# A change to a kernel

A Trainium2 kernel in raw Bass. Each change is traced through the code before it is run; then its result is given, and at the end why.

## The inputs

From the reference program:

~~~python
kernel_name = 'mk_gnn_ffn_d4_gnn_r8_fc1d30'
~~~

The reference program's inputs, by name, type and shape:

~~~text
x: float32 [512, 512]
src: int32 [8704]
dst: int32 [8704]
edge_attr_2: float32 [8704, 2]
edge_weight: float32 [8704]
L0_gnn_Wq: float32 [512, 512]
L0_gnn_bq: float32 [512]
L0_gnn_Wk: float32 [512, 512]
L0_gnn_bk: float32 [512]
L0_gnn_Wv: float32 [512, 512]
L0_gnn_bv: float32 [512]
L0_gnn_Wo: float32 [512, 512]
L0_gnn_bo: float32 [512]
L0_ffn_ln1_g: float32 [512]
L0_ffn_ln1_b: float32 [512]
L0_ffn_Wq: float32 [512, 512]
L0_ffn_bq: float32 [512]
L0_ffn_Wk: float32 [512, 512]
L0_ffn_bk: float32 [512]
L0_ffn_Wv: float32 [512, 512]
L0_ffn_bv: float32 [512]
L0_ffn_Wo: float32 [512, 512]
L0_ffn_bo: float32 [512]
L0_ffn_gate_W: float32 [512, 8]
L0_ffn_gate_b: float32 [8]
L0_ffn_W1: float32 [8, 512, 2048]
L0_ffn_b1: float32 [8, 2048]
L0_ffn_W2: float32 [8, 2048, 512]
L0_ffn_b2: float32 [8, 512]
L1_gnn_Wl: float32 [3, 512, 512]
L1_gnn_bl: float32 [3, 512]
L1_gnn_Wr: float32 [3, 512, 512]
L1_gnn_br: float32 [3, 512]
L1_gnn_We: float32 [3, 2, 512]
L1_gnn_att: float32 [3, 512]
L1_gnn_b_out: float32 [3, 512]
L1_gnn_gamma: float32 [3, 512]
L1_gnn_beta: float32 [3, 512]
L1_ffn_ln_g: float32 [512]
L1_ffn_ln_b: float32 [512]
L1_ffn_attn_w: float32 [512, 512]
L1_ffn_attn_b: float32 [512]
L1_ffn_gate_w: float32 [8, 512]
L1_ffn_fc1_w: float32 [8, 2048, 512]
L1_ffn_fc1_b: float32 [8, 2048]
L1_ffn_fc2_w: float32 [8, 512, 2048]
L1_ffn_fc2_b: float32 [8, 512]
L1_ffn_next_w: float32 [512, 512]
L1_ffn_next_b: float32 [512]
L2_gnn_weight: float32 [512, 512]
L2_gnn_bias: float32 [512]
L2_ffn_gate_w: float32 [512, 16]
L2_ffn_w1: float32 [16, 512, 256]
L2_ffn_b1: float32 [16, 256]
L2_ffn_w2: float32 [16, 256, 512]
L2_ffn_b2: float32 [16, 512]
L2_ffn_sw1: float32 [512, 256]
L2_ffn_sb1: float32 [256]
L2_ffn_sw2: float32 [256, 512]
L2_ffn_sb2: float32 [512]
L3_gnn_gate_W: float32 [512, 4]
L3_gnn_gate_b: float32 [4]
L3_gnn_Wl: float32 [4, 2, 512, 512]
L3_gnn_bl: float32 [4, 2, 512]
L3_gnn_Wr: float32 [4, 2, 512, 512]
L3_ffn_router_w: float32 [8, 512]
L3_ffn_w_gate: float32 [8, 512, 1024]
L3_ffn_w_up: float32 [8, 512, 1024]
L3_ffn_w_down: float32 [8, 1024, 512]
~~~

## The kernel

This version passes the check below. Parts that the changes do not touch are left out, as marked.

~~~python
from contextlib import ExitStack
import concourse.bass as bass
import numpy as np
from concourse import mybir
F32 = mybir.dt.float32
F16 = mybir.dt.float16
BF16 = mybir.dt.bfloat16
I32 = mybir.dt.int32
U32 = mybir.dt.uint32
F32R = mybir.dt.float32r
ALU = mybir.AluOpType
ACT = mybir.ActivationFunctionType
AX = mybir.AxisListType
P = 128
N = 512
D = 512
T = N // P
EDGES = 8704
ET = EDGES // P
EB = ET + T
EA = EB + T
# ... lines 22 to 24 left out
EXPERTS = 8
NEG = -1e30
EPS = 1e-5
FAR = 2.0 ** 50
# ... lines 29 to 36 left out
class Ticker:
    def __init__(self, sem):
        self.sem, self.base = sem, 0
    def at(self, n):
        return self.base + n
# ... lines 42 to 47 left out
    def link(self, ins):
        self.n += 1
        ins.then_inc(self.t.sem, 1)
        self.eng.wait_ge(self.t.sem, self.t.at(self.n) + self.loop)
# ... lines 52 to 57 left out
def bcast(v, n=P):
    return v.rearrange("(a d) -> a d", a=1).to_broadcast([n, v.shape[0]])
def sb(c, k, name, shape, dt=F32, side=None):
    k.uid += 1
    return c.enter_context(k.nc.sbuf_tensor(f"{name}_{k.uid}", shape, dt, side=side))
# ... lines 63 to 71 left out
    for ticker, n in pairs:
# ... lines 73 to 129 left out
        ch = Chain(v, k.dve_step)
# ... lines 131 to 210 left out
def split3(v, ch, parts, value, rest):
    ch.link(v.tensor_copy(parts[0], value))
    ch.link(v.tensor_tensor(rest, value, parts[0], ALU.subtract))
    ch.link(v.tensor_copy(parts[1], rest))
    ch.link(v.tensor_tensor(rest, rest, parts[1], ALU.subtract))
    return v.tensor_copy(parts[2], rest)
# ... lines 217 to 220 left out
class Adjacency:
# ... lines 222 to 229 left out
    def run(self, edges, early):
        k = self.k
        with ExitStack() as c:
            parts = sb(c, k, "parts", [P, ET, 7], BF16)
            rest = sb(c, k, "rest", [P, ET, 2])
            oh_s, oh_d = [[sb(c, k, n, [P, N], BF16) for _ in range(self.AHEAD)] for n in ("oh_s", "oh_d")]
            stats, mv = sb(c, k, "stats", [P, T, 6]), sb(c, k, "mv", [P, T, 2])
# ... lines 237 to 361 left out
def layernorm(k, x, rows, cols, gain=None, relu=False, early=None, gain_loaded=None):
    nc = k.nc
    with ExitStack() as c:
        stats = sb(c, k, "stats", [P, T, 6])
# ... lines 366 to 420 left out
    def __init__(self, k, c, x, rows, cols, gain=None, gain_loaded=None):
        self.k, self.x, self.rows, self.cols, self.gain, self.gain_loaded = k, x, rows, cols, gain, gain_loaded
        self.stats, self.root, self.normed, self.turned, self.cols_v, self.cols_a = signals(
            c, k, "norm_stats", "norm_root", "normed_rows", "norm_turned", "norm_cols_v", "norm_cols_a")
        self.st, self.mv, self.rstd = sb(c, k, "stats", [P, T, 6]), sb(c, k, "mv", [P, T, 2]), sb(c, k, "rstd", [P, T])
    def vector(self, v):
        k, x, rows, mv, rstd, gain = self.k, self.x, self.rows, self.mv, self.rstd, self.gain
        ch = Chain(v, k.dve_step)
# ... lines 429 to 473 left out
def mm_rows(pe, k, bank, cols, w, start=True, stop=True):
# ... lines 475 to 479 left out
def mm_cols(pe, k, bank, w, cols, start=True, stop=True):
# ... lines 481 to 485 left out
def attention(k, w, mask, base, out, more=None, counts=None, edges=None):
# ... lines 487 to 489 left out
    with ExitStack() as c:
        W = [sb(c, k, f"w{j}", [P, T, D]) for j in range(4)]
# ... lines 492 to 494 left out
        E = sb(c, k, "e", [P, 4, 2, N])
# ... lines 496 to 680 left out
class Routing:
    def __init__(self, k, c, cols, gate, bias, width, how, choices):
        self.k, self.cols, self.gate, self.bias, self.width, self.how = k, cols, gate, bias, width, how
# ... lines 684 to 690 left out
        self.at = sb(c, k, "at", [P, T, 8], U32)
# ... lines 692 to 698 left out
    def tensor(self, pe, bank=0):
        k, width = self.k, self.width
        pe.wait_ge(k.gate_loaded.sem, k.gate_loaded.at(32 if self.bias is not None else 16))
# ... lines 702 to 711 left out
        lg, mx, sm, top, at, atf, masks, wt = (self.lg, self.mx, self.sm, self.top, self.at, self.atf, self.masks,
                                               self.wt)
        ch = Chain(v, k.dve_step)
# ... lines 715 to 753 left out
    def scalar(self, a, bank=0):
        k = self.k
        a.wait_ge(k.gate_mm.sem, k.gate_mm.at(1))
        a.activation(self.logits_at[0:self.width, :], k.ps[0:self.width, bank, :], ACT.Copy).then_inc(k.gate_rows.sem, 1)
# ... lines 758 to 765 left out
class RoutedFfn:
    def __init__(self, k, c, r, norm, granules, w, hidden, gated, spread, result, beside=None, spare=None, y=None):
# ... lines 768 to 771 left out
        self.kept = [Ticker(k.c.enter_context(k.nc.semaphore(f"ffn_kept{granules}_{u}"))) for u in range(2)]
# ... lines 773 to 816 left out
    def first_weights(self, sp, g, e):
# ... lines 818 to 821 left out
        for at, ticker in ((0, k.ffn_first[u]), (half, k.ffn_second[u])):
            for q, m in enumerate((w["Wg"], w["Wu"]) if self.gated else (w["W1"],)):
                sp.dma_start(self.W1[u][q][:, :, at:at + half], m[bass.ds(e, 1)].rearrange(
                    "a (k p) n -> p (a k) n", p=P)[:, :, at:at + half]).then_inc(ticker.sem, 16)
# ... lines 826 to 959 left out
    def scalar(self, a):
# ... lines 961 to 964 left out
        def step(g):
# ... lines 966 to 968 left out
            for q in range(quads):
                a.wait_ge(k.ffn_mm.sem, k.ffn_mm.at(quads * g + q + 1))
                if self.gated:
# ... lines 972 to 974 left out
                    if q == quads - 1:
# ... lines 976 to 978 left out
                        a.activation(self.y[u], k.ps[:, 5 + u, :], ACT.Copy).then_inc(k.ffn_y.sem, 1)
# ... lines 980 to 1002 left out
        ch = Chain(v, k.dve_step)
# ... lines 1004 to 1009 left out
        n_e, before = k.ps[:, 2, 0:EXPERTS], k.ones[:, 0:EXPERTS]
# ... lines 1011 to 1032 left out
        ch = Chain(v, k.dve_step)
# ... lines 1034 to 1102 left out
        ch = Chain(v, k.dve_step)
# ... lines 1104 to 1123 left out
    def pool(self, gp):
# ... lines 1125 to 1136 left out
        first = EXPERTS - 1
# ... lines 1138 to 1145 left out
        if self.beside is not None:
            for q in range(self.quads):
                gp.wait_ge(k.ffn_hidden.sem, k.ffn_hidden.at(self.quads * first + q + 1))
# ... lines 1149 to 1151 left out
        last = gp.value_load(self.own_i[0:1, G + 1:G + 2], min_val=first, max_val=G - 1)
# ... lines 1153 to 1155 left out
        self.further(gp, last, first, G - 1, keep, after)
# ... lines 1157 to 1162 left out
    def run(self):
# ... lines 1164 to 1184 left out
        done(*[(t[u], n * halves[u]) for t, n in zip((k.ffn_first, k.ffn_second, k.ffn_third),
                                                      self.counts()) for u in range(2)],
             (self.first_places, 1), *[(x, 1) for x in (self.last_placed, self.last_turned, self.last_cols)],
             (self.last_added, T), (self.summed, 0 if self.out is None else T),
             (k.stored[0], 0 if self.out is None else 16 * T), (k.ffn_tok[0], 16 * (halves[0] - 1)), (k.ffn_tok[1], 16 * halves[1]),
             *[(k.ffn_back[q][t], 16) for q in range(choices) for t in range(T)],
             (k.emptied, 16 * (G - 1)), (k.chosen, 1), (k.ranks, 1), (k.placed_tokens, 1), (k.owned, 1),
             (k.ffn_sent, 16 * T * choices), (k.ffn_turned, G), (k.ffn_cols, G), (k.ffn_mm, quads * G),
             (k.ffn_hidden, quads * G), (k.ffn_out, G), (k.ffn_y, G), (k.ffn_act, quads * G if self.gated else 0))
class Gat:
# ... lines 1195 to 1214 stand in the diff
             "tile_cols", "aggregated")
        self.oht, self.pen = [sb(c, k, n, [P, EA * P], BF16) for n in ("oht", "pen")]
        spare = ahead.spare
        self.eaT = spare[:, 4096:4096 + self.QUADS * P // 2].bitcast(BF16)
        self.we = spare[:, 5312:5312 + 3 * D // 2].bitcast(BF16).rearrange("p (l n) -> p l n", l=3)
        self.pick = sb(c, k, "pick", [P, EA, T])
        self.dst_far = sb(c, k, "dst_far", [P, EA])
# ... lines 1222 to 1228 left out
        self.eac, self.L, self.sdot, self.me = [sb(c, k, n, [P, EA]) for n in ("eac", "L", "sdot", "me")]
# ... lines 1230 to 1234 left out
        room = ahead.room
# ... lines 1236 to 1238 left out
        self.r = [room[:, 4096 + u * D:4096 + (u + 1) * D] for u in range(QUAD)]
        weights = [room[:, 0:3072]] * 2 + [self.oht[:, 0:6144].bitcast(F32)]
        self.os, self.dh, self.dl = [[[w[:, b + u * n // 2:b + (u + 1) * n // 2].bitcast(F16) for u in range(DEEP)]
                                      for w in weights] for b, n in ((0, N), (DEEP * N // 2, P), (DEEP * (N + P) // 2, P))]
        tiles = [room[:, 5120:7168]] * 2 + [self.pen[:, 0:2 * T * N].bitcast(F32)]
        self.A = [[w[:, t * N:(t + 1) * N] for t in range(T)] for w in tiles]
# ... lines 1245 to 1252 stand in the diff
        self.own_f = room[:, 9472:9472 + EA]
        self.w_in, self.w_rest, self.w_br = room[0:72, 9664:9728], room[0:72, 9728:9792], room[0:24, 9888:9952]
        self.w3 = [room[0:72, 9792 + 32 * q:9824 + 32 * q].bitcast(BF16) for q in range(3)]
    def at(self, words, i, width):
        if i < T:
            return width * i
        x, s = words[i // WORD], 2 * (i % WORD) - {P: 0, D: 2}[width]
        return (x >> s if s > 0 else x << -s if s < 0 else x) & (width * (T - 1))
    def words(self, eng, first=0, last=EW):
        return [eng.value_load(self.k.words[0:1, w:w + 1], min_val=0, max_val=P * T ** WORD - 1)
                for w in range(first, last)]
    def layer_in(self, sp, l):
        k = self.k
        for j, m in enumerate(("L1_gnn_Wl", "L1_gnn_Wr")):
            if l:
                done_with = (self.xl_done, self.xr_done)[j]
# ... lines 1269 to 1272 left out
        for dst, m in ((self.bl, k.i["L1_gnn_bl"][l]),
                       (self.b_out, k.i["L1_gnn_b_out"][l]), (self.web[:, 0, :], k.i["L1_gnn_We"][l, 0]),
                       (self.web[:, 1, :], k.i["L1_gnn_We"][l, 1])):
            sp.dma_start(dst, bcast(m)).then_inc(self.vectors.sem, 16)
    def gains_in(self, sp, l):
        k = self.k
        for j, m in enumerate(("L1_gnn_gamma", "L1_gnn_beta")):
            sp.dma_start(self.gain[:, j, :], bcast(k.i[m][l])).then_inc(self.gain_rows.sem, 16)
            if l < self.LAYERS - 1:
                sp.dma_start(self.gain_c[:, j, :], k.i[("gat_gc", "gat_bc")[j]][l]).then_inc(self.gain_cols.sem, 16)
    def sync(self, sp):
        k = self.k
        for to, m in ((self.w_in[0:24, :], "L1_gnn_bl"), (self.w_br, "L1_gnn_br")):
            sp.dma_start(to, k.i[m].rearrange("l (a n) -> (l a) n", n=64)).then_inc(self.we_in.sem, 16)
        sp.dma_start(self.w_in[24:72, :], k.i["L1_gnn_We"].rearrange("l c (a n) -> (l c a) n", n=64)
# ... lines 1288 to 1293 stand in the diff
        sp.wait_ge(self.we_stored.sem, self.we_stored.at(48))
        for g in range(4):
            for j, q in enumerate((0, 1, 0, 2, 0, 1)):
                sp.dma_start(self.we[32 * g + 2 * j:32 * g + 2 * j + 2, :, :],
                             k.we_d[q, 3 * D:9 * D].rearrange("(l c n) -> c l n", l=3, c=2)
                             ).then_inc(self.we_loaded.sem, 16)
            sp.dma_start(self.we[32 * g + 12:32 * g + 15, :, :], k.we_d[:, 0:3 * D].rearrange("q (l n) -> q l n", l=3)
                         ).then_inc(self.we_loaded.sem, 16)
        for l in range(self.LAYERS):
            for t in range(T):
                sp.wait_ge(self.rows_ready.sem, self.rows_ready.at(T * l + t + 1))
                sp.dma_start(k.xl_d[t * P:(t + 1) * P, :], self.XL[:, t, :]).then_inc(self.rows_stored.sem, 16)
# ... lines 1306 to 1311 left out
            if l < self.LAYERS - 1:
                sp.dma_start(self.att, bcast(k.i["L1_gnn_att"][l + 1])).then_inc(self.vectors.sem, 16)
        sp.wait_ge(self.product.sem, self.product.at(EA * self.LAYERS))
        sp.wait_ge(self.linear.sem, self.linear.at(self.QUADS * self.LAYERS))
        self.ahead.first(sp)
    def pool(self, gp):
        k = self.k
        gp.memset(self.eap[:, :, 15:32], 0.0)
        gp.memset(self.eap[:, :, 12:15], 1.0).then_inc(k.pool_step.sem, 1)
        for l in range(self.LAYERS):
# ... lines 1322 to 1327 stand in the diff
                gp.indirect_dma_start(self.G[:, u, :], None, k.xl_d,
                                      bass.IndirectOffsetOnAxis(ap=k.src_i[:, i:i + 1].bitcast(U32), axis=0)
                                      ).then_inc(k.pool_slot[u].sem, 16)
    def landed(self, eng, l, i):
# ... lines 1332 to 1337 left out
    def tensor(self, pe):
        k = self.k
        pe.wait_ge(self.dst_out.sem, self.dst_out.at(1))
        pe.transpose(k.psb[0:EA, 7, 0:P], self.dstb, k.identb[:]).then_inc(self.dst_turned.sem, 1)
# ... lines 1342 to 1349 left out
    def turn_rows(self, pe, l, t):
        k = self.k
        pe.wait_ge(self.normed.sem, self.normed.at(T * l + t + 1))
        if l:
            pe.wait_ge(self.tile_cols.sem, self.tile_cols.at(T * l))
        for f in range(T):
# ... lines 1356 to 1385 stand in the diff
        pe.wait_ge(self.matrix[0].sem, self.matrix[0].at(16 * (l + 1)))
        for t in range(T):
            for f in range(T):
                if t == 0:
                    pe.wait_ge(self.cols.sem, self.cols.at(T * l + f + 1))
# ... lines 1391 to 1404 stand in the diff
                              start=(f == 0), stop=(f == T - 1))
            m.then_inc(self.xr_done.sem, 1)
    def edge_products(self, pe, l):
        k = self.k
        words = self.words(pe)
        pe.wait_ge(self.rows_ready.sem, self.rows_ready.at(T * (l + 1)))
        if l == 0:
            pe.wait_ge(self.we_loaded.sem, self.we_loaded.at(16 * 28))
        for two in range(0, EA, 2):
            for i in (two, two + 1):
# ... lines 1415 to 1422 left out
                pe.matmul(k.ps[:, (i + T) % DEEP, :], self.eaT[32 * g:32 * g + 15, q * P:(q + 1) * P],
# ... lines 1424 to 1492 left out
    def scalar(self, a):
# ... lines 1494 to 1496 left out
        a.wait_ge(self.dst_turned.sem, self.dst_turned.at(1))
        a.activation(self.dstT[0:EA, :], k.psb[0:EA, 7, 0:P], ACT.Copy).then_inc(self.dst_rows.sem, 1)
        for l in range(self.LAYERS):
            if l:
                a.wait_ge(self.gain_cols.sem, self.gain_cols.at(32 * l))
            for f in range(T):
                a.wait_ge(self.turned.sem, self.turned.at(T * l + f + 1))
                if l:
                    m = a.activation(k.NT[:, f, :], k.ps[:, f, :], ACT.Relu, scale=self.gain_c[:, 0, f:f + 1],
                                     bias=self.gain_c[:, 1, f:f + 1])
                else:
                    m = a.activation(k.NT[:, f, :], k.ps[:, f, :], ACT.Copy)
                m.then_inc(self.cols.sem, 1)
            for t in range(T):
# ... lines 1511 to 1527 stand in the diff
            for i in range(EA):
                if i >= DEEP:
                    a.wait_ge(self.added.sem, self.added.at(EA * l + i - DEEP + 1))
                a.activation(self.dh[l][i % DEEP], self.pen[:, i * P:(i + 1) * P], ACT.Relu, scale=-1.0,
                             bias=self.L[:, i:i + 1]).then_inc(self.high.sem, 1)
            a.wait_ge(self.added.sem, self.added.at(EA * (l + 1)))
            for t in range(T):
                a.activation(self.A[l][t], k.ps[:, T + t, :], ACT.Copy, accum_out=self.den[:, t:t + 1]
                             ).then_inc(self.tile_out.sem, 1)
            for t in range(T):
                self.roots(a, l + 1, t)
    def roots(self, a, n, t):
# ... lines 1540 to 1562 stand in the diff
        for t in range(T):
            last = v.bn_stats(self.st[:, t, :], k.X[:, t, :])
        ch.link(last)
        for t in range(T):
            v.bn_aggr(self.mv[:, t, :], self.st[:, t, :]).then_inc(self.stats.sem, 1)
        v.memset(self.XL[:, :, D + 1:ROW], 0.0)
        self.edges.unpack(v, ch)
        v.tensor_copy(self.dstb, k.dst_f[:]).then_inc(self.dst_out.sem, 1)
        for t in range(T):
            self.normalise(v, 0, t, k.X)
        self.tables(v)
        for l in range(self.LAYERS):
            self.biases(v, l)
            self.edge_logits(v, l, self.source_rows(v, l))
            self.edge_weights(v, l)
            self.gather_up(v, l)
        ch.close()
    def normalise(self, v, n, t, rows):
        v.wait_ge(self.root.sem, self.root.at(T * n + t + 1))
        self.ch.link(v.reciprocal(self.rstd[:, t:t + 1], self.rstd[:, t:t + 1]))
        v.tensor_scalar(self.k.N[:, t, :], rows[:, t, :], self.mv[:, t, 0:1], self.rstd[:, t:t + 1],
                        ALU.subtract, ALU.mult).then_inc(self.normed.sem, 1)
    def tables(self, v):
# ... lines 1586 to 1592 stand in the diff
        v.wait_ge(self.we_in.sem, self.we_in.at(48))
        ch.link(v.tensor_tensor(self.w_in[0:24, :], self.w_in[0:24, :], self.w_br, ALU.add))
        split3(v, ch, self.w3, self.w_in, self.w_rest).then_inc(self.we_split.sem, 1)
        ch.link(v.tensor_copy(self.own_f, k.own[:]))
# ... lines 1597 to 1607 stand in the diff
        for q in range(2):
            last = v.scalar_tensor_tensor(self.xr[:, q, :], self.web[:, q, :], 0.2, self.att, ALU.mult, ALU.mult,
                                          accum_out=self.wc[:, q:q + 1])
        ch.link(last)
        v.tensor_scalar(self.att8, self.att, 0.8, None, ALU.mult)
        v.tensor_tensor(self.b_out, self.b_out, self.bl, ALU.add)
        ch.link(v.tensor_scalar(self.eac[:], k.ea[:, :, 0], self.wc[:, 0:1], None, ALU.mult))
        ch.link(v.memset(self.M[:], -NEG))
        ch.link(v.scalar_tensor_tensor(self.eac[:], k.ea[:, :, 1], self.wc[:, 1:2], self.eac[:], ALU.mult, ALU.add))
    def base(self, v, l, step):
        k, ch = self.k, self.ch
        if step == 0:
            v.wait_ge(self.turned.sem, self.turned.at(T * (l + 1)))
            if l:
                v.wait_ge(self.gain_rows.sem, self.gain_rows.at(32 * l))
# ... lines 1623 to 1633 left out
    def source_rows(self, v, l):
        k, ch = self.k, self.ch
# ... lines 1636 to 1644 left out
        for t in range(T):
            bank, parts = k.ps[:, t, :], [self.XP[:, q, t, :] for q in range(2)]
            v.wait_ge(self.xr_done.sem, self.xr_done.at(T * l + t + 1))
# ... lines 1648 to 1652 left out
    def edge_logits(self, v, l, words):
# ... lines 1654 to 1668 left out
        def logits(i):
            v.wait_ge(self.dotted.sem, self.dotted.at(EA * l + i))
            v.wait_ge(self.linear.sem, self.linear.at(self.QUADS * l + i // QUAD))
            v.tensor_tensor(self.L[:, i - QUAD:i], self.part[:], self.sdot[:, i - QUAD:i], ALU.add
                            ).then_inc(self.logit.sem, 1)
        def lowest(i):
            at = self.at(words, i, P)
            v.wait_ge(self.logit.sem, self.logit.at(self.QUADS * l + i // QUAD + 1))
            if l == 0:
                v.wait_ge(self.pens.sem, self.pens.at(i + 1))
# ... lines 1679 to 1704 left out
    def edge_weights(self, v, l):
        k, ch, h = self.k, self.ch, EA // 2
# ... lines 1707 to 1709 left out
        split3(v, ch, [self.mp[:, :, q] for q in range(3)], self.mc[:], self.mrest[:]).then_inc(self.low_parts.sem, 1)
# ... lines 1711 to 1722 left out
        v.tensor_scalar(self.L[:], self.L[:], 0.0, None, ALU.min).then_inc(self.shifted.sem, 1)
# ... lines 1724 to 1727 left out
        v.tensor_copy(self.L[:], self.hi16[:]).then_inc(self.halves.sem, 1)
        ch.link(v.scalar_tensor_tensor(self.me[:], self.me[:], EX_SCALE, self.hi16[:], ALU.mult, ALU.subtract))
        for i in range(EA):
# ... lines 1731 to 1734 left out
            v.tensor_scalar(self.dl[l][i % DEEP], k.ramp[:, 0:P], k.dst_f[:, i:i + 1], self.me[:, i:i + 1],
                            ALU.is_equal, ALU.mult).then_inc(self.chosen.sem, 1)
    def gather_up(self, v, l):
        k, ch = self.k, self.ch
# ... lines 1739 to 1744 left out
        for t in range(T):
# ... lines 1746 to 1749 left out
            v.bn_aggr(self.mv[:, t, :], self.st[:, t, :]).then_inc(self.stats.sem, 1)
# ... lines 1751 to 1753 left out
    def finish(self, v, l, t):
        k, ch, rows = self.k, self.ch, self.k.N[:, t, :]
# ... lines 1756 to 1758 left out
        if t == 0:
            v.wait_ge(self.gain_rows.sem, self.gain_rows.at(32 * (l + 1)))
        ch.link(v.scalar_tensor_tensor(rows, rows, self.mv[:, t, 0:1], self.gain[:, 0, :], ALU.subtract, ALU.mult))
        v.wait_ge(self.root.sem, self.root.at(T * (l + 1) + t + 1))
        ch.link(v.reciprocal(self.rstd[:, t:t + 1], self.rstd[:, t:t + 1]))
        v.scalar_tensor_tensor(rows, rows, self.rstd[:, t:t + 1], self.gain[:, 1, :], ALU.mult, ALU.add
                               ).then_inc(self.normed.sem, 1)
        v.wait_ge(self.normed.sem, self.normed.at(T * (l + 1) + t + 1))
        ch.link(v.scalar_tensor_tensor(k.X[:, t, :], rows, 0.0, k.X[:, t, :], ALU.max, ALU.add))
        ch.link(v.bn_stats(self.ahead.st[:, t, :], k.X[:, t, :]))
        last = v.bn_aggr(self.ahead.mv[:, t, :], self.ahead.st[:, t, :])
        if t == T - 1:
            ch.link(last)
def gat(k, edges, ahead):
    with ExitStack() as c:
        g = Gat(k, c, c, edges, ahead)
        with k.nc.Block() as block:
# ... lines 1776 to 1785 left out
            def _(a):
                g.scalar(a)
            @block.vector
            def _(v):
# ... lines 1790 to 1796 stand in the diff
                                    g.tile_turned, g.tile_cols, g.aggregated)],
             *[(x, EA * L) for x in (g.product, g.dotted, g.low, g.widened, g.chosen, g.high, g.added)],
             (g.summed, EA // 2 * L))
        done((k.pool_step, 1), (k.counted, 2), (k.ranked, 1), (k.scattered, 16 * ET), (k.sorted, 16),
# ... lines 1801 to 1809 left out
class Positional:
    FF = 2048
    HT = FF // P
    def __init__(self, k, c):
        self.k, self.c = k, c
        self.st, self.mv = [sb(c, k, n, [P, T, m], side="right") for n, m in (("st", 6), ("mv", 2))]
        room = sb(c, k, "w1", [P, 2 * T * self.FF], side="right")
        self.room = room[:]
        self.room_at = k.nc.sbuf_top
        self.W1 = [room[:, u * T * self.FF:(u + 1) * T * self.FF].rearrange("p (f n) -> p f n", f=T) for u in range(2)]
        self.W2 = [sb(c, k, "w2", [P, self.HT, D], side="right")]
        self.spare = self.W2[0][:].rearrange("p s n -> p (s n)")
    def first(self, sp):
        self.load_first(sp, 0)
        self.load_second(sp, 0, experts=(0,))
    def room_second(self):
        self.W2.append(sb(self.c, self.k, "w2", [P, self.HT, D], side="right"))
    def load_first(self, sp, j, q=None):
        k = self.k
        for q in range(T) if q is None else (q,):
            for u in range(2):
                o = slice(q * 512, (q + 1) * 512)
                sp.dma_start(self.W1[u][:, :, o], rows_of(k.i["fc1T"][2 * j + u])[:, :, o]
                             ).then_inc(k.pos_first[u][q].sem, 16)
    def load_second(self, sp, j, q=None, experts=(0, 1)):
        k = self.k
        for q in range(T) if q is None else (q,):
            for u in experts:
                o = slice(q * T, (q + 1) * T)
                sp.dma_start(self.W2[u][:, o, :], rows_of(k.i["fc2T"][2 * j + u])[:, o, :]
                             ).then_inc(k.pos_second[u][q].sem, 16)
def positional_ffn(k, c, x):
# ... lines 1842 to 1847 left out
    with ExitStack() as c:
# ... lines 1849 to 1853 left out
        XA, W = sb(c, k, "xa", [P, T, N]), sb(c, k, "w", [P, T, D])
# ... lines 1855 to 1863 left out
        with k.nc.Block() as block:
            @block.sync
            def _(sp):
# ... lines 1867 to 1877 left out
                for j in range(1, PAIRS):
# ... lines 1879 to 1881 left out
                    if j == PAIRS - 1:
                        sp.wait_ge(biased.sem, biased.at(j))
                        sp.dma_start(nb, bcast(i_["L1_ffn_next_b"])).then_inc(k.loaded.sem, 16)
# ... lines 1885 to 1888 left out
            def _(pe):
                keep_busy(pe, k, 7, 9)
                for g in range(2):
                    for t in range(T):
                        pe.wait_ge(normed.sem, normed.at(T * g + t + 1))
                        for f in range(T):
                            m = pe.transpose(k.ps[:, T * g + f, t * P:(t + 1) * P], rows[g][:, t, f * P:(f + 1) * P],
                                             k.ident[:])
                            if t == T - 1:
                                m.then_inc(turned.sem, 1)
# ... lines 1899 to 1909 left out
                def first(j, q):
# ... lines 1911 to 1972 left out
            def _(a):
                for g in range(2):
                    if g:
                        a.wait_ge(stats.sem, stats.at(1))
                    a.activation(rstd[:, g, :], var[:] if g else x.mv[:, :, 1], ACT.Sqrt, bias=k.eps[:, 0:1]).then_inc(root.sem, 1)
                    if g:
                        a.wait_ge(k.loaded.sem, k.loaded.at(80))
                    for f in range(0, T, 1 + g):
                        a.wait_ge(turned.sem, turned.at(T * g + f + 1))
                        if g == 0:
                            a.activation(k.NT[:, f, :], k.ps[:, f, :], ACT.Copy).then_inc(cols_a.sem, 1)
                        else:
                            a.activation(N2T[:, f, :], k.ps[:, T + f, :], ACT.Identity, bias=gc[:, 1, f:f + 1],
                                         scale=gc[:, 0, f:f + 1]).then_inc(cols_a.sem, 1)
# ... lines 1987 to 1989 left out
                for n in range(T * PAIRS):
# ... lines 1991 to 1994 left out
                    for s in range(T):
                        for u in range(2):
                            m = a.activation(hT[:, T * q + s, u * SL:(u + 1) * SL],
                                             k.ps[:, 4 + q % 2, s * P + u * SL:s * P + (u + 1) * SL], ACT.Gelu,
                                             bias=b1[:, 2 * j + u, T * q + s:T * q + s + 1])
# ... lines 2000 to 2003 left out
            def _(v):
                ch = Chain(v, k.dve_step)
                v.wait_ge(root.sem, root.at(1))
                ch.link(v.reciprocal(rstd[:, 0, :], rstd[:, 0, :]))
                ch.link(v.tensor_tensor(var[:], x.mv[:, :, 1], rstd[:, 0, :], ALU.mult))
                v.tensor_tensor(var[:], var[:], rstd[:, 0, :], ALU.mult).then_inc(stats.sem, 1)
                for g in range(2):
                    if g:
                        v.wait_ge(root.sem, root.at(2))
                        ch.link(v.reciprocal(rstd[:, 1, :], rstd[:, 1, :]))
                        ch.link(v.tensor_tensor(rstd[:, 1, :], rstd[:, 1, :], rstd[:, 0, :], ALU.mult))
                    for t in range(T):
                        v.tensor_scalar(rows[g][:, t, :], k.X[:, t, :], x.mv[:, t, 0:1], rstd[:, g, t:t + 1],
                                        ALU.subtract, ALU.mult).then_inc(normed.sem, 1)
                v.wait_ge(k.loaded.sem, k.loaded.at(80))
                for f in (1, 3):
                    v.wait_ge(turned.sem, turned.at(T + f + 1))
# ... lines 2021 to 2075 left out
def graph_conv(k, beside):
    nc = k.nc
    AHEAD = 12
    with ExitStack() as c:
# ... lines 2080 to 2083 left out
        W, bias = sb(c, k, "w", [P, T, D]), sb(c, k, "bias", [P, D])
        sup, AT = sb(c, k, "sup", [P, T, D]), sb(c, k, "at", [P, T, N])
        rest = sb(c, k, "rest", [P, EB])
# ... lines 2087 to 2094 left out
        with nc.Block() as block:
            @block.sync
            def _(sp):
                sp.dma_start(W[:], rows_of(k.i["L2_gnn_weight"])).then_inc(k.loaded.sem, 16)
                sp.dma_start(bias[:], bcast(k.i["L2_gnn_bias"])).then_inc(k.loaded.sem, 16)
# ... lines 2100 to 2145 left out
            def _(a):
                a.activation(rstd[:], k.row_mv[:, :, 1], ACT.Sqrt, bias=k.eps[:, 0:1]).then_inc(k.conv_root.sem, 1)
# ... lines 2148 to 2157 left out
                for f in (0, 2):
                    a.wait_ge(k.conv_turned.sem, k.conv_turned.at(f + 1))
                    a.activation(k.NT[:, f, :], k.ps[:, f, :], ACT.Copy).then_inc(k.conv_cols_a.sem, 1)
                for i in range(1, EB):
                    weigh(i)
                    if i % 4 == 0 and i // 4 <= T:
                        t = i // 4 - 1
                        a.wait_ge(k.conv_out.sem, k.conv_out.at(t + 1))
                        a.activation(sup[:, t, :], k.ps[:, T + t, :], ACT.Copy).then_inc(k.sup_out.sem, 1)
                a.wait_ge(k.conv_added.sem, k.conv_added.at(EB))
                for f in (0, 2):
                    a.activation(AT[:, f, :], k.ps[:, f, :], ACT.Copy).then_inc(k.at_a.sem, 1)
# ... lines 2170 to 2214 left out
class ExpertChoice:
    E, CAP, FF = 16, 32, 256
    HT, GE = FF // P, P // CAP
    GROUPS = E // GE
    AHEAD = 3
    def __init__(self, k, c):
        E, CAP, FF, HT, GROUPS = self.E, self.CAP, self.FF, self.HT, self.GROUPS
# ... lines 2222 to 2247 left out
def expert_choice_ffn(k, x):
    nc = k.nc
    E, CAP, FF, HT, GE, GROUPS = x.E, x.CAP, x.FF, x.HT, x.GE, x.GROUPS
    with ExitStack() as c:
# ... lines 2252 to 2256 left out
        val, at, at_f = sb(c, k, "val", [E, CAP]), sb(c, k, "at", [E, CAP], U32), sb(c, k, "at_f", [E, CAP])
# ... lines 2258 to 2265 left out
        layernorm(k, k.X, k.N, k.NT, early=lambda sp: x.group(sp, 2))
        with nc.Block() as block:
# ... lines 2268 to 2274 left out
            def _(pe):
# ... lines 2276 to 2280 left out
                def turn(g):
                    pe.wait_ge(k.pool_slot[g].sem, k.pool_slot[g].at(16))
                    if g:
                        pe.wait_ge(k.turned[0].sem, k.turned[0].at(g))
# ... lines 2285 to 2289 left out
                def first(g):
                    u = g % x.AHEAD
                    pe.wait_ge(k.turned[0].sem, k.turned[0].at(g + 1))
# ... lines 2293 to 2302 left out
                def second(g):
                    u = g % x.AHEAD
                    pe.wait_ge(k.exped.sem, k.exped.at(g + 1))
                    if g:
                        pe.wait_ge(k.turned[1].sem, k.turned[1].at(g))
# ... lines 2308 to 2310 left out
                    pe.wait_ge(k.turned[1].sem, k.turned[1].at(g + 1))
# ... lines 2312 to 2409 left out
            def _(a):
# ... lines 2411 to 2416 left out
                for g in range(GROUPS + 1):
                    if g < GROUPS:
# ... lines 2419 to 2421 left out
                        a.activation(tokT[g % 2][:].rearrange("p f n -> p (f n)"), k.ps[:, 4, :], ACT.Copy
                                     ).then_inc(k.turned[0].sem, 1)
                        a.wait_ge(k.maxed.sem, k.maxed.at(g + 1))
                        a.activation(h[g % 2][:], h[g % 2][:], ACT.Gelu_apprx_tanh).then_inc(k.exped.sem, 1)
                    if g:
# ... lines 2427 to 2429 left out
                        a.activation(hT[(g - 1) % 2][:].rearrange("p s n -> p (s n)"), k.ps[:, 7, 0:HT * P],
                                     ACT.Copy).then_inc(k.turned[1].sem, 1)
# ... lines 2432 to 2443 left out
def sage(k):
    nc, i_ = k.nc, k.i
    E = 4
    with ExitStack() as c:
# ... lines 2448 to 2453 left out
        W = [[sb(c, k, "w", [P, T, D]) for _ in range(4)] for _ in range(2)]
# ... lines 2455 to 2471 left out
        with nc.Block() as block:
# ... lines 2473 to 2524 left out
            def _(a):
                norm.scalar(a)
                for t in range(T):
                    a.wait_ge(neighbors.sem, neighbors.at(t + 1))
                    a.activation(A0[:, t, :], k.ps[:, T + t, :], ACT.Copy).then_inc(meant.sem, 1)
# ... lines 2530 to 2569 left out
def program(nc, i, y):
    with ExitStack() as c:
        k = Kernel(nc, i, c)
        (k.loaded, k.mm, k.ready, k.copied, k.maxed, k.exped, k.probs, k.tp, k.av, k.heads, k.out,
         k.dve_step, k.pool_step, k.valued) = [Ticker(c.enter_context(nc.semaphore(n))) for n in (
             "loaded", "mm", "ready", "copied", "maxed", "exped", "probs", "tp", "av", "heads", "out",
             "dve_step", "pool_step", "valued")]
        k.slot = [Ticker(c.enter_context(nc.semaphore(f"slot{j}"))) for j in range(6)]
        k.pool_slot = [Ticker(c.enter_context(nc.semaphore(f"pool_slot{j}"))) for j in range(FAR_AHEAD)]
        k.turned = [Ticker(c.enter_context(nc.semaphore(f"turned{j}"))) for j in range(2)]
        k.counted, k.ranked, k.scattered, k.sorted = [Ticker(c.enter_context(nc.semaphore(n))) for n in (
            "counted", "ranked", "scattered", "sorted")]
        k.pos_first, k.pos_second = [[[Ticker(c.enter_context(nc.semaphore(f"{n}{u}{q}"))) for q in range(T)]
                                      for u in range(2)] for n in ("position_first", "position_second")]
        k.gate_loaded, k.gate_mm, k.gate_rows, k.gate_turned, k.gate_ready, k.gate_exped = [Ticker(c.enter_context(nc.semaphore(n))) for n in (
            "gate_loaded", "gate_mm", "gate_rows", "gate_turned", "gate_ready", "gate_exped")]
        k.gain_loaded = Ticker(c.enter_context(nc.semaphore("gain_loaded")))
        k.hidden_turned, k.ec_shared, k.ec_bias = [Ticker(c.enter_context(nc.semaphore(n))) for n in (
            "hidden_turned", "choice_shared", "choice_bias")]
        k.ec_first, k.ec_second = [[Ticker(c.enter_context(nc.semaphore(f"{n}{j}"))) for j in range(3)]
                                   for n in ("choice_first", "choice_second")]
        k.ffn_first, k.ffn_second, k.ffn_third, k.ffn_tok = [
            [Ticker(c.enter_context(nc.semaphore(f"{n}{u}"))) for u in range(2)] for n in (
                "ffn_first", "ffn_second", "ffn_third", "ffn_tok")]
        k.ffn_back = [[Ticker(c.enter_context(nc.semaphore(f"ffn_back{q}{t}"))) for t in range(T)] for q in range(2)]
        k.emptied, k.ffn_sent = [Ticker(c.enter_context(nc.semaphore(n))) for n in ("emptied", "ffn_sent")]
        k.stored = [Ticker(c.enter_context(nc.semaphore(f"stored{j}"))) for j in range(2)]
        k.ps = c.enter_context(nc.psum_tensor("ps", [P, 8, 512], F32))
        k.psb = k.ps[:].bitcast(BF16)
        k.X, k.N, k.NT, k.Cn = [sb(c, k, n, [P, T, D]) for n in ("X", "N", "NT", "Cn")]
        k.ident, k.ones, k.before = [sb(c, k, n, [P, P]) for n in ("ident", "ones", "before")]
        k.identb, k.onesb, k.beforeb = [sb(c, k, n, [P, P], BF16) for n in ("identb", "onesb", "beforeb")]
        k.zrow, k.ramp_f, k.ramp = sb(c, k, "zrow", [P, N]), sb(c, k, "ramp_f", [P, N]), sb(c, k, "ramp", [P, N], F16)
        k.node_i, k.node_f = sb(c, k, "node_i", [P, T], I32), sb(c, k, "node_f", [P, T])
# ... lines 2604 to 2606 left out
        k.src_f, k.dst_f = sb(c, k, "src_f", [P, EA]), sb(c, k, "dst_f", [P, EA])
        k.ea = sb(c, k, "ea", [P, EA, 2])
        k.inv_deg, k.has_out = sb(c, k, "inv_deg", [P, T]), sb(c, k, "has_out", [P, T])
        k.eps = sb(c, k, "eps", [P, 1])
# ... lines 2611 to 2616 stand in the diff
        k.at_d, k.val_d = nc.dram_tensor("at_d", (N,), I32).ap(), nc.dram_tensor("val_d", (N,), F32).ap()
        spread, result = [nc.dram_tensor(n, (G3 * P, D), F32).ap() for n in ("spread_d", "result_d")]
        cp = c.enter_context(ExitStack())
        with ExitStack() as ce:
            cs = ce.enter_context(ExitStack())
# ... lines 2622 to 2634 left out
            with ExitStack() as c1:
# ... lines 2636 to 2638 left out
                def gains(sp):
                    for x, m in zip(gb, ("L0_ffn_ln1_g", "L0_ffn_ln1_b")):
                        sp.dma_start(x, bcast(i[m])).then_inc(k.gain_loaded.sem, 16)
# ... lines 2642 to 2666 left out
def kernel(**inputs):
# ... lines 2668 to 2672 left out
    def turned(w):
# ... lines 2674 to 2697 left out
~~~

## The check

Each version is built for the chip and then run in the instruction-level simulator with its race detector on. The run must end, and the outputs must be finite and agree with the reference within bounds. A version can fail by a data race, a semaphore race, a deadlock, NaN or inf, wrong values, a read of memory that it has not written, or a refusal by the build. The simulator fills memory that was never written with NaN and refuses most reads of bytes that still belong to an earlier tile.

## Change 1, to the kernel above

~~~diff
--- before.py
+++ after.py
@@ -1195,20 +1195,22 @@
     LAYERS = 3
     QUADS = EA // QUAD
     GROUP = 4 * P
-    JOBS = 3 + QUADS
-    GROUPS = (0, 6, 12, 17, JOBS)
+    JOBS = 3
+    PIECE = EA // 4
+    PENS = 6
     def __init__(self, k, c, c_edges, edges, ahead):
         self.k, self.edges, self.ahead = k, edges, ahead
         nc = k.nc
-        (self.vectors, self.gain_rows, self.gain_cols, self.we_in, self.we_stored, self.we_loaded, self.rows_stored,
+        self.dst_back = [Ticker(k.c.enter_context(nc.semaphore(f"dst_back{q}"))) for q in range(4)]
+        (self.dst_stored, self.vectors, self.gain_rows, self.gain_cols, self.we_in, self.we_stored, self.we_loaded, self.rows_stored,
          *self.matrix) = [Ticker(k.c.enter_context(nc.semaphore(n))) for n in (
-             "gat_vectors", "gain_rows", "gain_cols", "we_in", "we_stored", "we_loaded", "rows_stored", "gat_wl", "gat_wr")]
-        (self.we_split, self.dst_out, self.dst_turned, self.dst_rows, self.ea_parts, self.job, self.job_v, self.job_a,
-         self.squared, self.stats, self.root, self.normed, self.turned, self.cols, self.xl_done, self.xr_done,
+             "dst_stored", "gat_vectors", "gain_rows", "gain_cols", "we_in", "we_stored", "we_loaded", "rows_stored", "gat_wl", "gat_wr")]
+        (self.we_split, self.dst_out, self.dst_turned, self.dst_rows, self.ea_parts, self.job, self.job_a,
+         self.owners, self.stats, self.root, self.normed, self.turned, self.cols, self.xl_done, self.xr_done,
          self.rows_ready, self.xr_parts, self.product, self.summed, self.dotted, self.linear, self.logit,
          self.low, self.widened, self.rows_copied, self.pens, self.low_turned, self.low_parts, self.looked_up, self.shifted, self.exped, self.halves,
          self.chosen, self.high, self.added, self.tile_out, self.tile_turned, self.tile_cols, self.aggregated) = signals(
-             c, k, "we_split", "dst_out", "dst_turned", "dst_rows", "ea_parts", "job", "job_v", "job_a", "squared",
+             c, k, "we_split", "dst_out", "dst_turned", "dst_rows", "ea_parts", "job", "job_a", "owners",
              "stats", "root", "normed", "gat_turned", "gat_cols", "xl_done", "xr_done", "rows_ready", "xr_parts",
              "product", "summed", "dotted", "linear", "logit", "low", "widened", "rows_copied", "pens", "low_turned", "low_parts",
              "looked_up", "shifted", "gat_exped", "halves", "chosen", "high", "added", "tile_out", "tile_turned",
@@ -1245,8 +1247,8 @@
         self.G = room[:, 7168:7168 + FAR_AHEAD * ROW].rearrange("p (u n) -> p u n", u=FAR_AHEAD)
         self.eap = room[:, 7168:7168 + EA * 16].bitcast(BF16).rearrange("p (i c) -> p i c", c=32)
         self.dstb = room[:, 8448:8448 + EA // 2].bitcast(BF16)
-        self.dstT, self.minus = room[:, 4096:4096 + P // 2].bitcast(BF16), room[:, 4160:4161]
-        self.sq = [room[:, 3072 + u * N:3072 + (u + 1) * N] for u in range(2)]
+        self.dstT = room[:, 4096:4096 + P // 2].bitcast(BF16)
+        self.dst_all = room[:, 11520:11520 + EA * P // 2].bitcast(BF16)
         self.p3 = [room[:, 8704 + q * EA:8704 + (q + 1) * EA].bitcast(BF16).rearrange("p (i c) -> p i c", c=2)
                    for q in range(3)]
         self.rest = room[:, 9216:9216 + 2 * EA].rearrange("p (i c) -> p i c", c=2)
@@ -1288,6 +1290,12 @@
                      ).then_inc(self.we_in.sem, 16)
         sp.dma_start(self.att, bcast(k.i["L1_gnn_att"][0])).then_inc(self.vectors.sem, 16)
         self.layer_in(sp, 0)
+        sp.wait_ge(self.dst_rows.sem, self.dst_rows.at(1))
+        sp.dma_start(k.dst_d.rearrange("(i p) -> i p", p=P), self.dstT[0:EA, :]).then_inc(self.dst_stored.sem, 16)
+        sp.wait_ge(self.dst_stored.sem, self.dst_stored.at(16))
+        for q in range(4):
+            o = slice(q * self.PIECE * P, (q + 1) * self.PIECE * P)
+            sp.dma_start(self.dst_all[:, o], bcast(k.dst_d[o])).then_inc(self.dst_back[q].sem, 16)
         sp.wait_ge(self.we_split.sem, self.we_split.at(1))
         for q in range(3):
             sp.dma_start(k.we_d[q].rearrange("(p n) -> p n", n=64), self.w3[q]).then_inc(self.we_stored.sem, 16)
@@ -1322,6 +1330,8 @@
             gp.wait_ge(self.rows_stored.sem, self.rows_stored.at(16 * T * (l + 1)))
             for i in range(T, EA):
                 u = (i - T) % FAR_AHEAD
+                if l == 0 and i == T:
+                    gp.wait_ge(self.owners.sem, self.owners.at(4))
                 if i >= T + FAR_AHEAD:
                     gp.wait_ge(self.product.sem, self.product.at(EA * l + i - FAR_AHEAD + 1))
                     gp.wait_ge(self.linear.sem, self.linear.at(self.QUADS * l + (i - FAR_AHEAD) // QUAD + 1))
@@ -1356,30 +1366,14 @@
             m = pe.transpose(k.ps[:, f, t * P:(t + 1) * P], k.N[:, t, f * P:(f + 1) * P], k.ident[:])
             if t == T - 1:
                 m.then_inc(self.turned.sem, 1)
-    def freed(self, pe, n):
-        if n >= T:
-            ticker, count = self.emptier(n - T)
-            pe.wait_ge(ticker.sem, ticker.at(count))
-    def emptier(self, n):
-        if n < 3:
-            return self.job_a, n + 1
-        q = n - 3
-        return (self.job_a, 4 + q // 2) if q % 2 else (self.job_v, 1 + q // 2)
-    def jobs(self, pe, first, last):
-        k = self.k
-        for n in range(first, last):
-            self.freed(pe, n)
-            if n < 3:
-                pe.wait_ge(self.ea_parts.sem, self.ea_parts.at(1))
-                for j in range(min(8, self.QUADS - 8 * n)):
-                    q = 8 * n + j
-                    m = pe.transpose(k.psb[:, n % T, j * P:(j + 1) * P],
-                                     self.eap[:, 4 * q:4 * q + 4, :].rearrange("p i c -> p (i c)"), k.identb[:])
-            else:
-                for u in range(4):
-                    i = 4 * (n - 3) + u
-                    m = pe.matmul(k.ps[:, n % T, u * P:(u + 1) * P], k.identb[0:EA, i:i + 1].to_broadcast([EA, P]),
-                                  self.dstT[0:EA, :], start=True, stop=True)
+    def jobs(self, pe):
+        k = self.k
+        pe.wait_ge(self.ea_parts.sem, self.ea_parts.at(1))
+        for n in range(self.JOBS):
+            for j in range(min(8, self.QUADS - 8 * n)):
+                q = 8 * n + j
+                m = pe.transpose(k.psb[:, n, j * P:(j + 1) * P],
+                                 self.eap[:, 4 * q:4 * q + 4, :].rearrange("p i c -> p (i c)"), k.identb[:])
             m.then_inc(self.job.sem, 1)
     def rows(self, pe, l):
         k = self.k
@@ -1391,14 +1385,11 @@
                 m = pe.matmul(k.ps[:, T + t, :], k.NT[:, f, t * P:(t + 1) * P], self.W[0][:, f, :],
                               start=(f == 0), stop=(f == T - 1))
             m.then_inc(self.xl_done.sem, 1)
-            if l == 0:
-                if t == 0:
-                    pe.wait_ge(self.dst_rows.sem, self.dst_rows.at(1))
-                self.jobs(pe, self.GROUPS[t], self.GROUPS[t + 1])
+            if l == 0 and t == 0:
+                self.jobs(pe)
         pe.wait_ge(self.matrix[1].sem, self.matrix[1].at(16 * (l + 1)))
         if l == 0:
-            pe.wait_ge(self.job_v.sem, self.job_v.at((self.QUADS + 1) // 2))
-            pe.wait_ge(self.job_a.sem, self.job_a.at(3 + self.QUADS // 2))
+            pe.wait_ge(self.job_a.sem, self.job_a.at(self.JOBS))
         for t in range(T):
             for f in range(T):
                 m = pe.matmul(k.ps[:, t, :], k.NT[:, f, t * P:(t + 1) * P], self.W[1][:, f, :],
@@ -1511,17 +1502,21 @@
                 a.wait_ge(self.xl_done.sem, self.xl_done.at(T * l + t + 1))
                 a.activation(self.XL[:, t, 0:D], k.ps[:, T + t, :], ACT.Copy).then_inc(self.rows_copied.sem, 1)
                 if l == 0:
-                    self.empty_jobs(a, self.GROUPS[t], self.GROUPS[t + 1])
+                    if t == 0:
+                        self.empty_jobs(a)
+                    if t < T - 1:
+                        self.penalties(a, t * self.PENS, (t + 1) * self.PENS)
             if l:
                 a.wait_ge(self.aggregated.sem, self.aggregated.at(T * l))
             for i in range(EA):
                 if i >= DEEP:
                     a.wait_ge(self.product.sem, self.product.at(EA * l + i - DEEP + 1))
+                if l == 0 and i % self.PIECE == 0:
+                    a.wait_ge(self.owners.sem, self.owners.at(i // self.PIECE + 1))
                 a.activation(self.wide[:, i % DEEP, :], self.oht[:, i * P:(i + 1) * P], ACT.Copy
                              ).then_inc(self.widened.sem, 1)
-                if l == 0:
-                    a.activation(self.pen[:, i * P:(i + 1) * P], k.ramp[:, 0:P], ACT.Square, scale=FAR,
-                                 bias=self.dst_far[:, i:i + 1]).then_inc(self.pens.sem, 1)
+                if l == 0 and i >= (T - 1) * self.PENS:
+                    self.penalties(a, i, i + 1)
             a.wait_ge(self.shifted.sem, self.shifted.at(l + 1))
             a.activation(self.me[:], self.L[:], ACT.Exp).then_inc(self.exped.sem, 1)
             a.wait_ge(self.halves.sem, self.halves.at(l + 1))
@@ -1540,23 +1535,16 @@
         a.wait_ge(self.stats.sem, self.stats.at(T * n + t + 1))
         a.activation(self.rstd[:, t:t + 1], self.mv[:, t, 1:2], ACT.Sqrt, bias=self.k.eps[:, 0:1]
                      ).then_inc(self.root.sem, 1)
-    def empty_jobs(self, a, first, last):
-        k = self.k
-        for n in range(first, last):
-            if self.emptier(n)[0] is not self.job_a:
-                continue
+    def penalties(self, a, first, last):
+        for i in range(first, last):
+            a.activation(self.pen[:, i * P:(i + 1) * P], self.k.ramp[:, 0:P], ACT.Square, scale=FAR,
+                         bias=self.dst_far[:, i:i + 1]).then_inc(self.pens.sem, 1)
+    def empty_jobs(self, a):
+        k = self.k
+        for n in range(self.JOBS):
             a.wait_ge(self.job.sem, self.job.at(n + 1))
-            if n < 3:
-                w = min(8, self.QUADS - 8 * n) * P
-                a.activation(self.eaT[:, n * 8 * P:n * 8 * P + w], k.psb[:, n % T, 0:w], ACT.Copy
-                             ).then_inc(self.job_a.sem, 1)
-            else:
-                q = n - 3
-                sq = self.sq[q // 2 % 2]
-                a.activation(sq, k.ps[:, n % T, :], ACT.Square, bias=self.minus).then_inc(self.squared.sem, 1)
-                a.wait_ge(self.squared.sem, self.squared.at(q // 2 + 1))
-                a.activation(self.oht[:, q * self.GROUP:(q + 1) * self.GROUP], sq, ACT.Relu, scale=-1.0,
-                             bias=k.ones[:, 0:1]).then_inc(self.job_a.sem, 1)
+            w = min(8, self.QUADS - 8 * n) * P
+            a.activation(self.eaT[:, n * 8 * P:n * 8 * P + w], k.psb[:, n, 0:w], ACT.Copy).then_inc(self.job_a.sem, 1)
     def vector(self, v):
         k = self.k
         self.ch = ch = Chain(v, k.dve_step)
@@ -1586,7 +1574,6 @@
         k, ch = self.k, self.ch
         split3(v, ch, self.p3, k.ea[:], self.rest)
         v.wait_ge(k.pool_step.sem, k.pool_step.at(1))
-        ch.link(v.tensor_scalar(self.minus, k.node_f[:, 0:1], -1.0, None, ALU.mult))
         for j, q in enumerate((0, 0, 1, 0, 2, 1)):
             last = v.tensor_copy(self.eap[:, :, 2 * j:2 * j + 2], self.p3[q])
         last.then_inc(self.ea_parts.sem, 1)
@@ -1597,11 +1584,11 @@
         v.tensor_scalar(self.dst_far[:], k.dst_f[:], -FAR, None, ALU.mult)
         for b in range(T):
             v.tensor_scalar(self.pick[:, :, b], self.own_f, float(b), None, ALU.is_equal)
-        for q in range(0, self.QUADS, 2):
-            n = q + 3
-            v.wait_ge(self.job.sem, self.job.at(n + 1))
-            v.tensor_scalar(self.oht[:, q * self.GROUP:(q + 1) * self.GROUP], k.ps[:, n % T, :], k.node_f[:, 0:1],
-                            None, ALU.is_equal).then_inc(self.job_v.sem, 1)
+        for q in range(4):
+            o = slice(q * self.PIECE * P, (q + 1) * self.PIECE * P)
+            v.wait_ge(self.dst_back[q].sem, self.dst_back[q].at(16))
+            v.tensor_scalar(self.oht[:, o], self.dst_all[:, o], k.node_f[:, 0:1], None, ALU.is_equal
+                            ).then_inc(self.owners.sem, 1)
     def biases(self, v, l):
         k, ch = self.k, self.ch
         v.wait_ge(self.vectors.sem, self.vectors.at(80 * (l + 1)))
@@ -1790,7 +1777,7 @@
                 g.vector(v)
         L, Q = g.LAYERS, g.QUADS
         done((g.we_split, 1), (g.dst_out, 1), (g.dst_turned, 1), (g.dst_rows, 1), (g.ea_parts, 1), (g.job, g.JOBS),
-             (g.job_a, 12), (g.job_v, 10), (g.squared, 9), (g.stats, T * (L + 1)), (g.root, T * (L + 1)),
+             (g.job_a, g.JOBS), (g.owners, 4), (g.stats, T * (L + 1)), (g.root, T * (L + 1)),
              (g.normed, T * (L + 1)), (g.low_turned, L), (g.low_parts, L), (g.looked_up, 2 * L), (g.shifted, L),
              (g.exped, L), (g.halves, L), (g.linear, Q * L), (g.logit, Q * L), (g.pens, EA),
              *[(x, T * L) for x in (g.turned, g.rows_copied, g.cols, g.xl_done, g.xr_done, g.rows_ready, g.xr_parts, g.tile_out,
@@ -2611,6 +2598,7 @@
         k.row_st, k.row_mv = sb(c, k, "row_st", [P, T, 6]), sb(c, k, "row_mv", [P, T, 2])
         G0, G3 = (N + EXPERTS * (P - 1)) // P, (2 * N + EXPERTS * (P - 1)) // P
         k.xl_d = nc.dram_tensor("xl_d", (N, ROW), F32).ap()
+        k.dst_d = nc.dram_tensor("dst_d", (EA * P,), BF16).ap()
         k.we_d = nc.dram_tensor("we_d", (3, 9 * D), BF16).ap()
         k.edges_d = nc.dram_tensor("edges_d", (EB * P, WORDS), F32).ap()
         k.rows_d = nc.dram_tensor("rows_d", (N, D), F32).ap()
~~~

### Trace

1. Hunks in order.
   - Class constants: `JOBS` 22 → 3, with new `PIECE` = 76//4 = 19 and `PENS` = 6. Semaphores `dst_back` (4), `dst_stored` and `owners` come in; `job_v` and `squared` go.
   - Views: `minus` and `sq` go; `dst_all` = `room[:, 11520:16384]` as bf16.
   - `sync`: `dstT` goes to DRAM `dst_d`, then four broadcast loads fill `dst_all`.
   - `pool`: waits `owners` 4 before the first gather.
   - PE: `freed` and `emptier` go; `jobs` is three groups of transposes in banks 0 to 2, run after t=0; the `dst_rows` and `job_v` waits go.
   - ACT: `empty_jobs` runs at t=0, `penalties` early at t=0..2, with `owners` waits in the widening loop.
   - `tables`: `minus` goes, and `oht` is built by four compares on `dst_all`.
   - `done` counts and the `dst_d` declaration.

2. Sizes. EDGES 8704 gives ET 68, EB 72, EA 76 and QUADS 19. `dst_all` needs 76*128 = 9728 bf16 = 4864 words; 11520 + 4864 = 16384, exactly the width of `room` (2*4*2048). Each piece is 19*128 = 2432 elements, and four make 9728. It fits with no spare word and no overrun. No SBUF allocation is added.

3. Is the new `oht` the same table? The old matmul picked row i of `dstT` and spread it over the partitions. `dstT[i, p]` now lands at `dst_d[i*128 + p]`, and `bcast` copies it to every partition at column i*128+p. The compare against `k.node_f[:, 0:1]` gives 1 or 0 as before. The source is still `dstb` in bf16, so rounding is unchanged. Both DMAs keep bf16 on both sides, so no cast is asked of the sync queue. The values agree.

4. Order of the DRAM round trip. SP waits `dst_rows` 1, stores with +16 on `dst_stored`, waits 16, then loads piece q on its own `dst_back[q]`. The Trainium skill's DMA page says that only the full completion count orders a later DMA that reads the written bytes; `self.dst_stored.at(16)` is that count. The vector engine waits `dst_back[q]` 16 before compare q. No two loads share a semaphore.

5. Can the new waits form a cycle? SP's wait needs ACT's copy of bank 7, which needs `dst_turned` from PE and `dst_out` from the vector engine, all before `tables`. The `we_in` loads are issued before the new SP wait, so the vector wait `we_in` 48 is met. `we_split` comes from the vector engine before its `dst_back` waits. ACT waits `job` 1..3, and PE's `jobs` needs only `ea_parts`. No cycle appears in these lines.

6. Bank 7 after the removal of `pe.wait_ge(self.dst_rows.sem, ...)`. The t=3 row product writes `ps[:, 7, :]`, which ACT reads into `dstT`. PE still waits `cols` 1..4 in `rows`, and those come from ACT activations behind the `dstT` copy on a strict FIFO queue. The bank has been read by then.

7. Banks 0 to 2. The transposes overwrite the banks that `NT` was copied from; `cols` 1..4 were awaited at t=0, before `jobs`. The second product, into banks 0..3, starts after `job_a` 3, the number of ACT copies. `eaT` is covered by the same wait.

8. Gathers into `G` from word 7168. The pool now waits `owners` 4, so every read of `dst_all` is finished. `eap` at the same words is read by PE's transposes, which precede `xl_done` for t=1, and through it ACT's copies of the later rows. The lines where `rows_copied` is consumed are left out.

9. `oht` readers. ACT waits `owners` 1, 2, 3, 4 at i = 0, 19, 38, 57. Piece q holds edges 19q to 19q+18, so i=18 reads piece 0 and i=75 reads piece 3. Nothing is read early.

10. Count of `pens`. Early calls cover 0..5, 6..11 and 12..17; the loop adds 18..75. That is 76 in edge order, as `self.pens.at(i + 1)` and `(g.pens, EA)` need.

11. Operands of the moved penalties. At t=0 ACT runs `a.activation(self.pen[...], self.k.ramp[:, 0:P], ACT.Square, scale=FAR, bias=self.dst_far[:, i:i + 1])`. Who has written `dst_far`? The vector engine, in `tables`: `v.tensor_scalar(self.dst_far[:], k.dst_f[:], -FAR, None, ALU.mult)`, which carries no increment. It stands after `last.then_inc(self.ea_parts.sem, 1)`, the `we_in` wait, the add, `split3` with `we_split`, and the `own_f` copy.

12. What does ACT await before edge 0's penalty? Its last waits are `turned`, `xl_done` 1 and `job` 1..3. `turned` rests on `normed`, before `tables`. `xl_done` 1 rests on `matrix[0]` and `cols`. `job` adds `pe.wait_ge(self.ea_parts.sem, self.ea_parts.at(1))`, still before the `dst_far` write. `penalties` itself has no wait. The first semaphore that could prove the write, `owners` 1, is awaited by ACT only at i=0 of the later loop, after 18 penalties.

13. Could t=1 or t=2 supply the order? They wait `xl_done` 2 and 3, from PE, which awaits nothing more from the vector engine between those products. All 18 early penalties are unordered with the write. The chain link on `dve_step` is waited on by the vector engine only.

14. Was it ordered before? The old job 7 called `freed`, which waited `emptier(3)` = `job_v` 1. The vector engine incremented that after `dst_far`, and ACT waited on job 9 (n=8) and later ones before its widening loop. The removed `freed` and `job_v` were therefore the indirect ordering for `dst_far`, and nothing replaces it for the moved reads.

15. Which symptom comes first? After `ea_parts`, ACT still copies three banks, up to 1024 columns each, roughly 1 µs apiece at 0.83 ns per element. The vector engine has about eight small operations once `we_in` has landed. The write may well land first in simulated time, so NaN or unwritten bytes are only possible. The missing order holds on every schedule.

16. Forecast: the DRAM round trip, bank reuse and counts hold, while the early penalties read `dst_far` with no wait behind its vector write. The race detector should report that pair as a data race; an unwritten read is the lesser alternative if the `we_in` loads are late.

Verdict before the run: it fails with a data race (chance of passing: 6 in 100).

### Result

The version failed with a data race.

~~~text
RaceCondition: Single-core race (core 0)
READ(w1_172) without proper synchronization with prior op WRITE(w1_172) which is DVE instruction #656, but this READ is only synchronized with DVE instructions through #655.
Prior Instruction I-16046 : DVE TensorCopy wait:S[dve_step]>=130 out=[dt.bfloat16@w1_172_set+17712:[[32768, 128], [1, 152]]] in=[dt.float32@w1_172_set+9216:[[16384, 128], [1, 152]]] 
Current Instruction I-16052 : DVE TensorCopy out=[dt.bfloat16@w1_172_set+14344:[[32768, 128], [32, 76], [1, 2]]] in=[dt.bfloat16@w1_172_set+17712:[[32768, 128], [1, 152]]] 
~~~

## Trying a fix

Instruction I-16046, DVE #656, is the last copy of `split3(v, ch, self.p3, k.ea[:], self.rest)`: it reads `rest` (word 9216) and writes `p3[2]` at bf16 element 17712 = 2*(8704+2*76). I-16052 reads those elements for j=4, writing `eap` at 14344 = 2*7168+8, synchronised only through #655. `split3` returns that copy unlinked; the deleted `ch.link` on `minus` had supplied the wait. A repair can wait for #656, or a later vector instruction, before the copies.

Steps 11 to 14 also stand: `dst_far` is written after `ea_parts`, so early penalties read it unordered. Putting a linked `dst_far` write where `minus` stood cures both: it waits past #656 and precedes `ea_parts`, which reaches the scalar engine through `job`. Linking only `split3` would leave `dst_far` open.

~~~diff
--- before.py
+++ after.py
@@ -1575,4 +1575,5 @@
         split3(v, ch, self.p3, k.ea[:], self.rest)
         v.wait_ge(k.pool_step.sem, k.pool_step.at(1))
+        ch.link(v.tensor_scalar(self.dst_far[:], k.dst_f[:], -FAR, None, ALU.mult))
         for j, q in enumerate((0, 0, 1, 0, 2, 1)):
             last = v.tensor_copy(self.eap[:, :, 2 * j:2 * j + 2], self.p3[q])
@@ -1582,5 +1583,4 @@
         split3(v, ch, self.w3, self.w_in, self.w_rest).then_inc(self.we_split.sem, 1)
         ch.link(v.tensor_copy(self.own_f, k.own[:]))
-        v.tensor_scalar(self.dst_far[:], k.dst_f[:], -FAR, None, ALU.mult)
         for b in range(T):
             v.tensor_scalar(self.pick[:, :, b], self.own_f, float(b), None, ALU.is_equal)
~~~

The link orders the `p3[2]` copy before all six `eap` copies, and `ea_parts` followed by `job` orders `dst_far` before the first penalty. `dst_f` is already read for `dstb` before `tables`, so the earlier read is likely safe. The chain regains the one step it lost, and no space or semaphore total changes. The risk left is a further ordering that the removed `job_v` waits carried, or a reader of `room` in left-out lines that overlaps `dst_all`. Chance of passing: 80 in 100.

The patched version passed the check.

The patched version passed, though it was not run on a chip. The patch cures the reported fault by a linked later instruction. The one moved line also orders `dst_far` before `ea_parts`; no run showed that second pair failing, and none tested its cure alone. The `eap` copies and `ea_parts` now wait for the `dst_far` write. For the reported pair alone, a wait before the copy for j = 4, the only one that reads `p3[2]`, would have been enough; it need not stand before all the copies. The forecast's left-out lines remain unseen.

## Why change 1 failed

The deciding rule is in the message: a Vector read needs a semaphore wait, or an explicit drain, covering the earlier Vector write. Before the change, the wait on the `minus` write, a later instruction on the same in-order engine, gave that cover; `pool_step` says nothing about Vector. The Trainium skill's VectorE page agrees that DRAIN does not make such a read safe, but measured that one intervening Vector operation removes the staleness. Four copies (j = 0 to 3) intervene here, so a chip would likely be unharmed by this pair; not run.

The trace in hindsight. The forecast kind of failure, a data race, was right, but by a cause other than the reported one. Steps 11 to 14 decided it on `dst_far`, a second unordered pair by the printed lines; the patched version no longer has it. No message shows it.

Step 1 noted that "`minus` goes", yet no step asked which wait left with its `ch.link`. Step 16 is false: "The race detector should report that pair"; it reported another pair, both on Vector.

Recounting confirms 4864 words, 76 penalties, 18 of them early, and eight Vector operations after `ea_parts`, the last being the `dst_far` write. The patched version keeps the DRAM round trip and the `owners` waits, so the check accepts them. Step 8 left the unseen `rows_copied` use open.

To carry over. When a change removes a wait, be it the `ch.link` of an instruction no longer used or a wait between engines, list which earlier writes that wait also covered, here the last copy returned by `split3`, and find what orders their readers now.
